# A change to a kernel

A Trainium2 kernel in raw Bass. Each change is traced through the code before it is run; then its result is given, and at the end why.

## The inputs

From the reference program:

~~~python
kernel_name = 'mk_gps_d1_gnn_r8_4f2f99'
~~~

The reference program's inputs, by name, type and shape:

~~~text
x: float32 [12500, 256]
src: int32 [200000]
dst: int32 [200000]
edge_weight: float32 [200000]
L0_gnn_W: float32 [256, 256]
L0_gnn_b: float32 [256]
L0_mix_Wq: float32 [256, 256]
L0_mix_Wkv: float32 [512, 256]
L0_mix_Wproj: float32 [256, 256]
L0_mix_bproj: float32 [256]
L0_ffn_Wg: float32 [256, 8]
L0_ffn_bg: float32 [8]
L0_ffn_bias: float32 [8]
L0_ffn_W1: float32 [8, 256, 512]
L0_ffn_b1: float32 [8, 512]
L0_ffn_W2: float32 [8, 512, 256]
L0_ffn_b2: float32 [8, 256]
~~~

## The kernel

This version passes the check below. Parts that the changes do not touch are left out, as marked.

~~~python
from contextlib import ExitStack
from concourse.bass import DynSlice
class Steps:
    def __init__(self, eng, sem):
        self.eng, self.sem, self.base, self.count = eng, sem, 0, 0
    def done(self, instruction):
        instruction.then_inc(self.sem, 1)
        self.count += 1
    def settle(self):
        self.eng.wait_ge(self.sem, self.base + self.count)
    def mark(self):
        return self.base + self.count
# ... lines 13 to 18 left out
def gps_layer(nc, x, src, dst, edge_weight, gnn_W, gnn_b, mix_Wq, mix_Wkv, mix_Wproj, mix_bproj,
# ... lines 20 to 25 left out
    Offset = bass.IndirectOffsetOnAxis
# ... lines 27 to 34 left out
    EXPERTS, _, HID = ffn_W1.shape
# ... lines 36 to 58 left out
    SET, SETS, RING = 4, 4, 8
    TT = -(-((NG * P + NB * (P - 1)) // P) // SET) * SET
    RSEG = -(-TT // P)
    TC = RSEG * P
    LIST = 1 << (TC * P // G8 + SLOTS // G8 - 1).bit_length()
    PART_MAX = 4
    TSETS = TT // SET
    assert (TSETS // SETS + 1) * SETS * SET <= TC and TSETS % SETS
    TURNS_G = TSETS // SETS
# ... lines 68 to 72 left out
    assert MIX_TURN + 1 + PAIRS < TURNS_G and 2 * PAIRS == NB and MIX_TURN % 2 and RING == 2 * SETS
# ... lines 74 to 97 left out
    with ExitStack() as whole:
        def sem(name):
            return whole.enter_context(nc.semaphore(name))
# ... lines 101 to 183 left out
        records = sb("records", [P, TC, 3], I32, early)
# ... lines 185 to 190 left out
        message = sb("message", [P, SETS, SET, C], F32, early)
        lane = sb("lane", [P, 1], F32, early)
        select = sb("select", [P, 2, SET, P], F32, early)
# ... lines 194 to 239 left out
        xtile_f = sb("xtile_f", [P, 1], F32, route)
        xtile_i = sb("xtile_i", [P, 2, 1], I32, route)
        fxn_t = sb("fxn_t", [P, 2, KC, 2 * P], F32, route)
        logit_t = sb("logit_t", [EXPERTS, 4, 2 * P], F32, route)
        newton_turn = sb("newton_turn", [P, TB], F32, route)
        route.close()
        bank = [whole.enter_context(nc.psum_tensor(f"bank{i}", [P, 512], F32)) for i in range(8)]
        s_const = sem("s_const")
        s_passed = sem("s_passed")
        s_pool = sem("s_pool")
        s_dve = sem("s_dve")
        s_act = sem("s_act")
        s_edges = sem("s_edges")
        s_sources = sem("s_sources")
        s_first_w = sem("s_first_w")
        s_x_group = [sem(f"s_x_group{i}") for i in range(3)]
        s_x_read = sem("s_x_read")
        s_row_scale = sem("s_row_scale")
        s_x_pair = [sem(f"s_x_pair{i}") for i in range(4)]
        s_wload = sem("s_wload")
        s_zeroed = sem("s_zeroed")
        s_blank = sem("s_blank")
        s_block = sem("s_block")
        s_block_dram = sem("s_block_dram")
        s_block_psum = sem("s_block_psum")
        s_block_g = sem("s_block_g")
        s_hots = sem("s_hots")
        s_hots_read = sem("s_hots_read")
        s_counts = sem("s_counts")
        s_rank = sem("s_rank")
        s_words = sem("s_words")
        s_turned = sem("s_turned")
        s_turned_out = sem("s_turned_out")
        s_table_psum = sem("s_table_psum")
        s_tables = sem("s_tables")
        s_rows = [sem(f"s_rows{i}") for i in range(STEP)]
        s_hot_t = sem("s_hot_t")
        s_from_q = sem("s_from_q")
        s_looked = sem("s_looked")
        s_found = sem("s_found")
        s_dest = sem("s_dest")
        s_hot_w = sem("s_hot_w")
        s_placed = sem("s_placed")
        s_placed_out = sem("s_placed_out")
        s_listed = [sem(f"s_listed{i}") for i in range(4)]
        s_late = sem("s_late")
        s_read_back = [sem(f"s_read_back{i}") for i in range(2)]
        s_join_psum = sem("s_join_psum")
        s_joined = sem("s_joined")
        s_back_psum = sem("s_back_psum")
        s_back_out = sem("s_back_out")
        s_records = sem("s_records")
        s_past = sem("s_past")
        s_tile_psum = sem("s_tile_psum")
        s_tile_row = sem("s_tile_row")
        s_wt_psum = sem("s_wt_psum")
        s_wt = sem("s_wt")
        s_var = sem("s_var")
        s_std = sem("s_std")
        s_xn = sem("s_xn")
        s_xt_psum = sem("s_xt_psum")
        s_xt = sem("s_xt")
        s_proj = sem("s_proj")
        s_h_read = sem("s_h_read")
        s_h_out = [sem(f"s_h_out{i}") for i in range(4)]
        s_xt_out = [sem(f"s_xt_out{i}") for i in range(4)]
        s_x_in = [sem(f"s_x_in{i}") for i in range(2)]
        s_xt_in = [sem(f"s_xt_in{i}") for i in range(2)]
        s_k_psum = sem("s_k_psum")
        s_v_psum = sem("s_v_psum")
        s_k_split = sem("s_k_split")
        s_v = sem("s_v")
        s_k = sem("s_k")
        s_ctx = sem("s_ctx")
        s_mixw_psum = sem("s_mixw_psum")
        s_mixw = sem("s_mixw")
        s_q_psum = sem("s_q_psum")
        s_q_split = sem("s_q_split")
        s_q = sem("s_q")
        s_den = sem("s_den")
# ... lines 320 to 326 stand in the diff
        s_added = sem("s_added")
        s_w1 = sem("s_w1")
        s_w2 = sem("s_w2")
        s_table = sem("s_table")
        s_kept = [sem(f"s_kept{i}") for i in range(TURNS)]
        s_fin = sem("s_fin")
        s_logit_psum = sem("s_logit_psum")
        s_logit = sem("s_logit")
        s_gate = sem("s_gate")
        s_gate_read = sem("s_gate_read")
        s_route = sem("s_route")
        s_route_psum = sem("s_route_psum")
        s_rank_out = sem("s_rank_out")
        s_route_done = sem("s_route_done")
        s_xtile_dram = sem("s_xtile_dram")
        s_xtile_row = [sem(f"s_xtile_row{i}") for i in range(2)]
        s_fxn = sem("s_fxn")
        s_sent = [sem(f"s_sent{h}") for h in range(2)]
        s_fx = [sem(f"s_fx{i}") for i in range(UNIT_RING)]
        s_fxt_psum = sem("s_fxt_psum")
        s_fxt = sem("s_fxt")
        s_w1_now = sem("s_w1_now")
        s_split = sem("s_split")
        s_marked = sem("s_marked")
        s_hid_psum = sem("s_hid_psum")
        s_hid = sem("s_hid")
        s_fy_psum = sem("s_fy_psum")
        s_y_read = sem("s_y_read")
        s_fy = sem("s_fy")
        s_y_out = sem("s_y_out")
        fx_end, hid_n = 2 * UNIT_RING * CR, 2 * KH * 2 * P
        fx = acc[:, 0:2 * UNIT_RING, :].rearrange("p (s j) c -> p s j c", j=2)
        hid_t = acc_flat[:, fx_end:fx_end + hid_n].rearrange("p (s k n) -> p s k n", s=2, k=KH)
        w1_now = acc_flat[:, fx_end + hid_n + 4 * C:fx_end + hid_n + 4 * C + 2 * KC * HID].rearrange("p (s n) -> p s n", s=2)
        assert fx_end + hid_n + 4 * C + 2 * KC * HID <= 2 * HALF_BEGIN[1] * CR
        fy = acc_flat[:, fx_end + hid_n:fx_end + hid_n + 4 * C].rearrange("p (s j c) -> p s j c", s=2, j=2)
        table_flat = table[:, :, :].rearrange("p e n -> p (e n)")
        block = whole.enter_context(nc.Block())
        LISTED = [64 * len(range(i, K, 4)) for i in range(4)]
        PARTS = [(0, 1), (1, 5), (5, 9), (9, RSEG)]
        def part_of(k):
            return 1 + sum(b * P <= k * SET for a, b in PARTS)
        x_full = x[0:(NB - 1) * P, :].rearrange("(b p) c -> p b c", p=P)
        x_pairs = x[0:(NB - 2) * P, :].rearrange("(g u p) c -> g p u c", u=2, p=P)
        def load_last_pair(eng, to, signal):
            eng.dma_start(to[:, 0, :], x[(NB - 2) * P:(NB - 1) * P, :]).then_inc(signal, 16)
            eng.dma_start(to[0:LAST, 1, :], x[(NB - 1) * P:N, :]).then_inc(signal, 16)
            eng.dma_start(to[LAST:P, 1, :], x[0:P - LAST, :]).then_inc(signal, 16)
        def pair_of(slot):
            return x_buf[:, slot, :].rearrange("p (u c) -> p u c", u=2)
        BLANK = -(-UX[1] // M)
        N_BLANKS = 2 + 2 * -(-UX[1] // BLANK)
        def blank_units(eng, half, first, end):
            to = x_sorted[half].rearrange("(t j p) c -> j p t c", j=2, p=P)
            for j in range(2):
                eng.dma_start(to[j][:, first:end, :],
                              blank_rows[:, half, j, :].unsqueeze(1).to_broadcast([P, end - first, CR])).then_inc(s_blank, 16)
        STORED = [16 * len(range(i, PAIRS, 4)) for i in range(4)]
        N_SOURCE_LOADS, N_EDGE_LOADS = 3, 6
        TURNED = SEG + -(-SEG // 4)
        BANK_BATCHES = 512 // (2 * GS)
        @block.sync
        def _(sp):
            sp.wait_ge(s_const, 1)
            for tile, arr, signal in ((src_i, src, s_sources), (w_in, edge_weight.bitcast(I32), s_edges), (dst_i, dst, s_edges)):
                whole_rows = FULL_SEG * P * P
                sp.dma_start(tile[:, 0:FULL_SEG, :],
                             arr[0:whole_rows].rearrange("(s p j) -> p s j", p=P, j=P)).then_inc(signal, 16)
                sp.dma_start(tile[0:TAIL_FULL, FULL_SEG, :],
                             arr[whole_rows:whole_rows + TAIL_FULL * P].rearrange("(p j) -> p j", j=P)).then_inc(signal, 16)
                sp.dma_start(tile[TAIL_FULL:TAIL_FULL + 1, FULL_SEG, 0:TAIL_REST],
                             arr[whole_rows + TAIL_FULL * P:E].rearrange("(a j) -> a j", a=1)).then_inc(signal, 16)
            sp.dma_start(gnn_w[:, :, :], gnn_W.rearrange("(k p) n -> p k n", p=P)).then_inc(s_first_w, 16)
            def load_group(j):
                to = x_buf[:, j % 3 * 4:j % 3 * 4 + 4, :]
                if j < XGROUPS - 1:
                    sp.dma_start(to.rearrange("p g (u c) -> p (g u) c", u=2),
                                 x_full[:, XG * j:XG * (j + 1), :]).then_inc(s_x_group[j % 3], 16)
                else:
                    load_last_pair(sp, to[:, 0, :].rearrange("p (u c) -> p u c", u=2), s_x_group[j % 3])
# ... lines 407 to 542 left out
                    load_unit(1, sp.snap(m * 4 + (slot - UX[0])), m * 4 + slot, slot)
        @block.gpsimd
        def _(pool):
            steps = Steps(pool, s_pool)
            pool.memset(src_i[:, SEG - 1, :], NB * P)
            pool.memset(dst_i[:, SEG - 1, :], 0)
            pool.memset(w_in[:, SEG - 1, :], 0).then_inc(s_const, 1)
            steps.done(pool.memset(blank_rows[:, :, :, :], 0.0))
            steps.settle()
            for half in range(2):
                pool.iota(blank_rows[:, half, :, C:C + 1], [[P, 2], [0, 1]], base=2 * P * HALF_BEGIN[1 - half], channel_multiplier=1,
                          allow_small_or_imprecise_dtypes=True)
            pool.memset(zeros_list[:, :], 0.0).then_inc(s_const, 1)
            pool.iota(iota_b[:, :], [[1, NB]], base=0, channel_multiplier=0, allow_small_or_imprecise_dtypes=True)
            pool.iota(iota_q[:, :], [[1, P]], base=0, channel_multiplier=0, allow_small_or_imprecise_dtypes=True)
            pool.iota(row_no[:, :], [[1, 1]], base=0, channel_multiplier=1, allow_small_or_imprecise_dtypes=True)
            pool.iota(slot_group[:, :, :], [[0, STEP], [1, PER]], base=0, channel_multiplier=PER,
                      allow_small_or_imprecise_dtypes=True)
            steps.done(pool.iota(spill_at[:, :, :], [[0, -(-K // 4)], [SLOTS // G8, 4]], base=TC * P // G8, channel_multiplier=0,
                                 allow_small_or_imprecise_dtypes=True))
            steps.done(pool.memset(is_block[:, :], 1.0))
            pool.memset(eps_col[:, :], EPS)
            pool.memset(counts[:, :, :, :], 0.0)
            steps.done(pool.memset(half_mask[:, :], 1.0))
            steps.done(pool.memset(ones_bf[:, :], 1.0))
            steps.done(pool.memset(ident[:, :], 0.0))
            steps.done(pool.memset(tri_f[:, :], 1.0))
            steps.settle()
            pool.affine_select(out=spill_at[:, :, :], in_=spill_at[:, :, :], pattern=[[0, -(-K // 4)], [0, 4]], compare_op=ALU.is_ge,
                               fill=0.0, base=-NB, channel_multiplier=1)
            pool.affine_select(out=is_block[:, :], in_=is_block[:, :], pattern=[[0, 1]], compare_op=ALU.is_ge,
                               fill=0.0, base=NB - 1, channel_multiplier=-1)
            pool.affine_select(out=half_mask[:, 0:1], in_=half_mask[:, 0:1], pattern=[[0, 1]], compare_op=ALU.is_ge,
                               fill=0.0, base=P // 2 - 1, channel_multiplier=-1)
            pool.affine_select(out=tri[:, :], in_=ones_bf[:, :], pattern=[[1, P]], compare_op=ALU.is_gt,
                               fill=0.0, base=0, channel_multiplier=-1)
            pool.affine_select(out=tri_f[:, :], in_=tri_f[:, :], pattern=[[1, P]], compare_op=ALU.is_gt,
                               fill=0.0, base=0, channel_multiplier=-1)
            steps.done(pool.affine_select(out=ident[:, :], in_=ident[:, :], pattern=[[-1, P]], compare_op=ALU.not_equal,
                                          fill=1.0, base=0, channel_multiplier=1))
            steps.settle()
            pool.tensor_copy(ident_s[:, :], ident[:, :])
            pool.affine_select(out=diff_f[:, :], in_=ident[:, :], pattern=[[-1, P]], compare_op=ALU.not_equal,
                               fill=-1.0, base=1, channel_multiplier=1).then_inc(s_const, 1)
            def pass_gate():
                pool.sem_inc(s_passed, 1)
            pool.wait_ge(s_zeroed, 16 * G8)
            for c in range(K):
                pool.wait_ge(s_placed_out, c + 1)
                pool.wait_ge(s_dest, c // STEP + 1)
                pass_gate()
                for i in range(PER):
                    pool.indirect_dma_start(
                        out=lists, out_offset=Offset(ap=dest_i[:, c, i:i + 1], axis=0),
                        in_=placed[:, c % 4, i * G8 * PIECES:(i + 1) * G8 * PIECES], in_offset=None).then_inc(s_listed[c % 4], 16)
            for i in range(4):
                pool.wait_ge(s_listed[i], LISTED[i])
            for slot in range(4):
                pool.wait_ge(s_xt_out[slot], STORED[slot])
                pool.wait_ge(s_h_out[slot], STORED[slot])
            pool.iota(iota_tile[:, :], [[1, TC]], base=0, channel_multiplier=0, allow_small_or_imprecise_dtypes=True)
            steps.done(pool.tensor_copy(ident_bf[:, :], ident[:, :]))
            steps.settle()
            pool.engine_nop().then_inc(s_late, 1)
            pool.iota(iota_n[:, :], [[1, P]], base=0, channel_multiplier=0, allow_small_or_imprecise_dtypes=True)
            pool.iota(lane[:, :], [[1, 1]], base=0, channel_multiplier=1, allow_small_or_imprecise_dtypes=True)
            steps.done(pool.memset(head_mask[:, :], 1.0))
            steps.done(pool.memset(row_ok[:, :, :], 1.0))
            steps.settle()
            pool.affine_select(out=row_ok[:, 1, :], in_=row_ok[:, 1, :], pattern=[[0, P]], compare_op=ALU.is_ge,
                               fill=0.0, base=LAST - 1, channel_multiplier=-1)
            heads = head_mask[:, :].rearrange("p (h d) -> p h d", d=HD)
            steps.done(pool.affine_select(out=heads, in_=heads, pattern=[[-HD, P // HD], [0, HD]],
                                          compare_op=ALU.is_ge, fill=0.0, base=0, channel_multiplier=1))
            steps.settle()
            steps.done(pool.affine_select(out=heads, in_=heads, pattern=[[HD, P // HD], [0, HD]],
                                          compare_op=ALU.is_ge, fill=0.0, base=HD - 1, channel_multiplier=-1))
            steps.settle()
            pool.engine_nop().then_inc(s_late, 1)
            pool.wait_ge(s_first_w, 48)
# ... lines 623 to 634 stand in the diff
                    pool.wait_ge(s_agg, k - SETS + 1)
                gather_set(k)
            pool.wait_ge(s_added, TSETS)
            pool.iota(iota_e[:, 0, :], [[1, EXPERTS]], base=0, channel_multiplier=0, allow_small_or_imprecise_dtypes=True)
            pool.iota(iota_e[:, 1, :], [[1, EXPERTS]], base=-EXPERTS, channel_multiplier=0, allow_small_or_imprecise_dtypes=True)
            pool.iota(table[:, :, C + KH:C + KH + 1], [[1, EXPERTS], [0, 1]], base=-EXPERTS, channel_multiplier=0,
                      allow_small_or_imprecise_dtypes=True)
            pool.iota(iota_x[:, :], [[1, 1]], base=0, channel_multiplier=1,
                      allow_small_or_imprecise_dtypes=True).then_inc(s_const, 1)
            pool.iota(acc[:, :, C:C + 1], [[P, NB], [0, 1]], base=0, channel_multiplier=1, allow_small_or_imprecise_dtypes=True)
            pool.memset(last_ok[:, :], 1.0)
            steps.done(pool.memset(past_end[:, :], float((NB - 1) * P - 2 * P)))
            steps.settle()
            pool.affine_select(out=last_ok[:, :], in_=last_ok[:, :], pattern=[[0, 1]], compare_op=ALU.is_ge,
                               fill=0.0, base=LAST - 1, channel_multiplier=-1).then_inc(s_const, 1)
            steps.done(pool.affine_select(out=past_end[:, :], in_=past_end[:, :], pattern=[[0, 1]], compare_op=ALU.is_ge,
                                          fill=0.0, base=-LAST, channel_multiplier=1))
            steps.settle()
            steps.done(pool.tensor_tensor(acc[:, NB - 1, C:C + 1], acc[:, NB - 1, C:C + 1], past_end[:, :], ALU.subtract))
            steps.settle()
            def send(half, i):
                b, k = 2 * HALF_BEGIN[half] + i // 2, i % 2
                pool.indirect_dma_start(
                    out=x_sorted[half], out_offset=Offset(ap=token_pos[:, b, k:k + 1], axis=0),
                    in_=acc[:, b, :], in_offset=None).then_inc(s_sent[half], 16)
            def add_unit(u, slot, ring):
                pool.wait_ge(s_fy, u + 1)
                if not (isinstance(u, int) and u == 0):
                    pool.wait_ge(s_y_out, u * 32)
                pass_gate()
                for j in range(2):
                    pool.indirect_dma_start(
                        out=out, out_offset=Offset(ap=row_of[:, ring, j:j + 1], axis=0),
                        in_=fy[:, slot, j, :], in_offset=None, compute_op=ALU.add).then_inc(s_y_out, 16)
            pool.wait_ge(s_blank, 16 * N_BLANKS)
            pool.wait_ge(s_route_done, 1)
            pool.wait_ge(s_fxn, HALF_PAIRS[0])
            pass_gate()
            for i in range(4 * HALF_PAIRS[0]):
                gated = i // 2 - BESIDE
                if i % 2 == 0 and 0 < gated <= HALF_PAIRS[1]:
                    pool.wait_ge(s_gate, HALF_PAIRS[0] + gated)
                    pass_gate()
                send(0, i)
            for turn in range(TURNS):
                pool.wait_ge(s_kept[turn], 32 if turn == TURNS - 1 else 16)
            sends, sent = 4 * HALF_PAIRS[1], 0
            for u in range(UX[0]):
                if u == ROUTED:
                    pool.wait_ge(s_route_done, 2)
                    pool.wait_ge(s_fxn, PAIRS)
                    pass_gate()
                while u >= ROUTED and sent < min(sends, AHEAD + sends * (u - ROUTED) // (SPREAD - ROUTED)):
                    send(1, sent)
                    sent += 1
                add_unit(u, u % 2, u % UNIT_RING)
            assert sent == sends
            for slot in range(1, 4):
                add_unit(UX[0] - 1 + slot, slot % 2, slot)
            with pool.Fori(UX[0] // 4 + 1, GROUPS) as m:
                for slot in range(4):
                    add_unit(m * 4 + slot, slot % 2, slot)
            pool.wait_ge(s_y_out, 32 * UXS)
        @block.scalar
        def _(act):
            steps = Steps(act, s_act)
            for r in range(-(-SEG // 4)):
                n = min(4, SEG - 4 * r) * P
                act.wait_ge(s_block_psum, r + 1)
                act.activation(block_g[:, 4 * P * r:4 * P * r + n, :],
                               bank[7 - r % 2][:, 0:n].unsqueeze(2).to_broadcast([P, n, 2]), ACT.Copy).then_inc(s_block_g, 1)
            act.wait_ge(s_const, 3)
            def row_stats(j):
                first, n = XG * j, min(XG, NB - XG * j)
                act.wait_ge(s_x_group[j % 3], 16 * (j // 3 + 1) if j < XGROUPS - 1 else 16 * (j // 3 + 3))
                rows_of = x_buf[:, j % 3 * 4:j % 3 * 4 + 4, :].rearrange("p g (u c) -> p (g u) c", u=2)
                for i in range(n):
                    b = first + i
                    steps.done(act.activation(rows_of[:, i, :], rows_of[:, i, :], ACT.Identity, accum_out=row_sum[:, b:b + 1]))
                steps.settle()
# ... lines 715 to 928 left out
        def _(pe):
# ... lines 930 to 981 left out
                                 rank_g[:, m * GS:(m + 1) * GS].unsqueeze(2).to_broadcast([P, GS, 4]),
                                 start=True, stop=True, skip_group_check=True)
                for c in range(STEP):
                    pe.wait_ge(s_hot_t, m * STEP + c + 1)
                    for g in range(GC):
                        at = 4 * (c * GC + g)
                        nc.tensor.matmul(bank[4][:, at:at + 4], hot_t[0:NB, c, g * P:(g + 1) * P],
                                         place_bf[0:NB, m * STEP + c, g, :, :].rearrange("p h c -> p (h c)"),
                                         start=False, stop=True, skip_group_check=True)
                pe.wait_ge(s_from_q, m + 1)
                for i in range(STEP * PER):
                    c, u = i // PER, i % PER
                    at = C + 3 * i
                    nc.tensor.matmul(bank[4][:, at:at + 3], from_q[:, i, 2:P + 2], jump_bf[:, m * STEP + c, 0:3],
                                     start=True, stop=False, skip_group_check=True)
                    next_run = from_q[:, i - 1, 2:P + 2] if u else from_q[:, i + PER - 1, 1:P + 1]
                    last = nc.tensor.matmul(bank[4][:, at + 2:at + 3], next_run, jump_bf[:, m * STEP + c, 3:4],
                                            start=False, stop=True, skip_group_check=True)
                last.then_inc(s_looked, 1)
            def place(c):
                pe.wait_ge(s_hot_w, c + 1)
                if c >= 2:
                    pe.wait_ge(s_placed_out, c - 1)
                for g in range(GC):
                    last = nc.tensor.matmul(bank[2 + c % 2][:, 0:P], hot_q[:, c % STEP, g, :],
                                            hot_w[:, c % STEP, g, :, :].rearrange("p r w -> p (r w)").bitcast(BF16),
                                            start=(g == 0), stop=(g == GC - 1))
                last.then_inc(s_placed, 1)
            def transpose_rows(g):
                pe.wait_ge(s_xn, g + 1)
                if g >= 2:
                    pe.wait_ge(s_xt, g - 1)
                for k in range(KC):
                    for u in range(2):
                        at = u * C + k * P
                        last = nc.tensor.transpose(bank[5 + g % 2][:, (k * 2 + u) * P:(k * 2 + u + 1) * P],
                                                   x_buf[:, 4 + g % 2, at:at + P], ident[:, :])
                last.then_inc(s_xt_psum, 1)
            def project(g):
                pe.wait_ge(s_xt, g + 1)
                if g >= 2:
                    pe.wait_ge(s_h_read, g - 1)
                for u in range(2):
                    for k in range(KC):
                        at = (k * 2 + u) * P
                        last = nc.tensor.matmul(bank[g % 2][:, u * C:(u + 1) * C], x_buf[:, 6 + g % 4, at:at + P], gnn_w[:, k, :],
                                                start=(k == 0), stop=(k == KC - 1))
                last.then_inc(s_proj, 1)
            pe.wait_ge(s_tables, 4)
            pe.wait_ge(s_turned_out, TURNED)
            pe.wait_ge(s_first_w, 16)
            look(0)
            for m in range(M):
                if m + 1 < M:
                    look(m + 1)
                g = 2 * m
                place(m * STEP)
                transpose_rows(g)
                place(m * STEP + 1)
                project(g)
                if g + 1 < PAIRS:
                    transpose_rows(g + 1)
                place(m * STEP + 2)
                if g + 1 < PAIRS:
                    project(g + 1)
            pe.wait_ge(s_xt, PAIRS)
            pe.wait_ge(s_h_read, PAIRS)
            pe.wait_ge(s_late, 1)
            def join(seg):
                pe.wait_ge(s_read_back[seg % 2], 16 * (seg // 2 + 1))
                if seg >= 2:
                    pe.wait_ge(s_joined, seg - 1)
                for h in range(G8):
                    last = nc.tensor.matmul(bank[6 + seg % 2][:, :], ident_bf[:, :], read_back[:, seg % 2, h, :],
                                            start=(h == 0), stop=(h == G8 - 1))
                last.then_inc(s_join_psum, 1)
            pe.wait_ge(s_past, 1)
            for i in range(-(-TC // 512)):
                n = min(512, TC - 512 * i)
                nc.tensor.matmul(bank[i][0:1, 0:n], ones_bf[0:NB, 0:1], past_tile[0:NB, 512 * i:512 * i + n],
# ... lines 1062 to 1074 stand in the diff
            def turn_weights():
                pe.wait_ge(s_tile_row, -(-TC // 512))
                pe.wait_ge(s_wload, 16 * 3)
                for i in range(4):
                    for k in range(KC):
                        for a in range(2):
                            last = nc.tensor.transpose(bank[i][:, (k * 2 + a) * P:(k * 2 + a + 1) * P],
                                                       w_nat[:, 2 * i + a, k * P:(k + 1) * P], ident[:, :])
                    last.then_inc(s_wt_psum, 1)
            join(0)
            for seg in range(RSEG):
                if seg + 1 < RSEG:
                    join(seg + 1)
                if seg == 5:
                    turn_weights()
                pe.wait_ge(s_joined, seg + 1)
                if seg >= 2:
                    pe.wait_ge(s_back_out, seg - 1)
                for c in range(PIECES):
                    last = nc.tensor.matmul(bank[4 + seg % 2][:, c * P:(c + 1) * P], joined[:, seg % 2, :, c],
                                            ident_bf[:, :], start=True, stop=True)
                last.then_inc(s_back_psum, 1)
                if RSEG - 1 - AHEAD_SETS <= seg < RSEG - 1:
                    if seg == RSEG - 1 - AHEAD_SETS:
                        pe.wait_ge(s_wt, 4)
                    aggregate(seg - (RSEG - 1 - AHEAD_SETS), seg - (RSEG - 1 - AHEAD_SETS), True)
            for k in range(AHEAD_SETS, RING):
                aggregate(k, k, True)
            pe.wait_ge(s_back_out, RSEG)
            pe.wait_ge(s_late, 2)
            def project_kv(half, ps, cols, signal):
                for u in range(2):
                    for k in range(KC):
                        last = nc.tensor.matmul(ps[:, u * C:(u + 1) * C], xt_in[:, half, k, u * P:(u + 1) * P],
                                                w_cat[:, k, cols:cols + C], start=(k == 0), stop=(k == KC - 1))
                last.then_inc(signal, 1)
            def context(first=False):
                for u in range(2):
                    for h in range(KC):
                        at, k_cols = h * (P + 1), act_kq[:, u * C + h * P:u * C + (h + 1) * P]
                        if first and u == 1:
                            nc.tensor.matmul(bank[7][:, at:at + P], k_cols, v_sb[:, u, h, 0:P],
                                             start=False, stop=True, skip_group_check=True)
                            last = nc.tensor.matmul(bank[7][:, at + P:at + P + 1], k_cols, row_ok[:, 1, 0:1],
                                                    start=False, stop=True, skip_group_check=True)
                        else:
                            last = nc.tensor.matmul(bank[7][:, at:at + P + 1], k_cols, v_sb[:, u, h, 0:P + 1],
                                                    start=(first and u == 0 and h == 0), stop=True, skip_group_check=True)
                last.then_inc(s_ctx, 1)
            def aggregate_turn(i, half, first=False):
                for s in range(SETS):
                    slot = half * SETS + s
                    aggregate(i * RING + slot, slot, first)
                    yield s
            def context_turn(i, half, first=False):
                unit = i * 2 + (half - 2)
                for s in aggregate_turn(i, half):
                    if s == 0:
                        pe.wait_ge(s_xt_in[half], i * 16)
                        if not first:
                            pe.wait_ge(s_k_split, unit)
                        project_kv(half, bank[4], 0, s_k_psum)
                    elif s == 1:
                        if not first:
                            pe.wait_ge(s_v, unit)
                        project_kv(half, bank[5], C, s_v_psum)
                    elif s == 3:
                        pe.wait_ge(s_k, unit + 1)
                        pe.wait_ge(s_v, unit + 1)
                        context(first)
            context_turn(1, 0, first=True)
            context_turn(1, 1)
            for i in range(2, MIX_TURN // 2):
                for half in range(2):
                    context_turn(i, half)
            context_turn(MIX_TURN // 2, 0)
            for s in aggregate_turn(MIX_TURN // 2, 1):
                if s == 0:
                    pe.wait_ge(s_mixw, 1)
                    for h in range(KC):
# ... lines 1155 to 1206 left out
            for k in range((MIX_TURN + 1 + PAIRS) * SETS, TSETS):
# ... lines 1208 to 1325 left out
        def _(dve):
# ... lines 1327 to 1380 left out
            for b in range(M):
# ... lines 1382 to 1388 left out
                for _ in range(2):
                    next(other, None)
            for _ in other:
# ... lines 1392 to 1571 left out
            def select_tile(k, j):
                return V.tensor_scalar(select[:, k % 2, j, :], iota_n[:, :], records[:, k * SET + j, 1:2].bitcast(F32),
                                       records[:, k * SET + j, 2:3].bitcast(F32), ALU.is_equal, ALU.mult)
            def add_set(slot, blocks):
                for j in range(SET):
# ... lines 1577 to 1579 left out
                    if j < SET - 1:
# ... lines 1581 to 1583 left out
            block_registers = [dve.alloc_register(f"block{j}") for j in range(SET)]
            def set_turn(k, slot, i, first=False):
                dve.wait_ge(s_records, part_of(k))
                for j in range(SET):
                    made = select_tile(k, j)
                made.then_inc(s_select, 1)
                if not first:
                    blocks = load_offsets(dve, block_registers, tile_row, k * SET - SET, SET, (NB - 1) * CR)
# ... lines 1592 to 1595 left out
            for nth, (a, b) in enumerate(PARTS):
# ... lines 1597 to 1601 left out
                steps.done(V.tensor_single_scalar(records[:, part, 0], w1_i, (1 << 14) - 1, ALU.bitwise_and))
# ... lines 1603 to 1605 left out
                steps.done(V.tensor_copy(records[:, part, 1].bitcast(F32), fa))
# ... lines 1607 to 1613 left out
                steps.done(V.tensor_tensor(records[:, part, 2], fb, fa, ALU.bitwise_or))
                steps.settle()
                steps.done(V.tensor_scalar(fa, records[:, part, 2].bitcast(F32), 0.0, lane[:, 0:1], ALU.is_equal, ALU.mult))
                steps.settle()
                V.tensor_tensor(records[:, part, 0], records[:, part, 0], fa, ALU.max).then_inc(s_records, 1)
# ... lines 1619 to 1667 left out
            def plain_turn(i, half):
                for s in range(SETS):
                    slot = half * SETS + s
# ... lines 1671 to 1709 left out
            def mix_turn(i, half, first=False):
                g = i * 2 + (half - MIX_TURN - 1)
                for slot in plain_turn(i, half):
                    if slot == 0 and not first:
                        add_mix(g - 1, i * RING + half * SETS)
# ... lines 1715 to 1734 left out
            for slot in plain_turn(end // 2, end % 2):
                if slot == 0:
                    add_mix(PAIRS - 1, end * SETS)
            for k in range((end + 1) * SETS, TSETS):
# ... lines 1739 to 1741 left out
            add_set((TSETS - 1) % 2, load_offsets(dve, block_registers, tile_row, TT - SET, SET, (NB - 1) * CR))
# ... lines 1743 to 1893 left out
            for _ in route_half(0):
# ... lines 1895 to 1902 left out
            def route_on(count):
                for _ in range(count):
# ... lines 1905 to 1986 left out
~~~

## The check

Each version is built for the chip and then run in the instruction-level simulator with its race detector on. The run must end, and the outputs must be finite and agree with the reference within bounds. A version can fail by a data race, a semaphore race, a deadlock, NaN or inf, wrong values, a read of memory that it has not written, or a refusal by the build. The simulator fills memory that was never written with NaN and refuses most reads of bytes that still belong to an earlier tile.

## Change 1, to the kernel above

~~~diff
--- before.py
+++ after.py
@@ -320,7 +320,7 @@
         s_qn = sem("s_qn")
         s_mix = sem("s_mix")
         s_mix_added = sem("s_mix_added")
-        s_message = [sem(f"s_message{i}") for i in range(SETS)]
+        s_message = [[sem(f"s_message{i}_{j}") for j in range(SET)] for i in range(SETS)]
         s_acc_made = sem("s_acc_made")
         s_select = sem("s_select")
         s_agg = sem("s_agg")
@@ -623,12 +623,17 @@
             steps.done(pool.tensor_tensor(bias_row[:, :], bias_in[:, 0, :], bias_in[:, 1, :], ALU.add))
             steps.settle()
             pool.engine_nop().then_inc(s_late, 1)
+            def landed(tile):
+                k, j = tile // SET, tile % SET
+                pool.wait_ge(s_message[k % SETS][j], k // SETS * 16 + 16)
             def gather_set(k):
                 pass_gate()
                 for j in range(SET):
+                    if k or j >= 2:
+                        landed(k * SET + j - 2)
                     pool.indirect_dma_start(
                         out=message[:, k % SETS, j, :], out_offset=None, in_=h_table,
-                        in_offset=Offset(ap=records[:, k * SET + j, 0:1], axis=0)).then_inc(s_message[k % SETS], 16)
+                        in_offset=Offset(ap=records[:, k * SET + j, 0:1], axis=0)).then_inc(s_message[k % SETS][j], 16)
             for k in range(TSETS):
                 pool.wait_ge(s_records, part_of(k))
                 if k >= SETS:
@@ -1062,13 +1067,10 @@
                                  start=True, stop=True).then_inc(s_tile_psum, 1)
             def aggregate(k, slot, first=False):
                 pe.wait_ge(s_select, k + 1)
-                if first:
-                    pe.wait_ge(s_message[slot % SETS], slot // SETS * 64 + 64)
-                else:
-                    pe.wait_ge(s_message[slot % SETS], (k - slot % SETS) * 16 + 64)
                 if not (first and slot < 2):
                     pe.wait_ge(s_added, k - 1)
                 for j in range(SET):
+                    pe.wait_ge(s_message[k % SETS][j], k // SETS * 16 + 16)
                     ps = bank[(slot % 2) * 2 + j // 2][:, (j % 2) * C:(j % 2 + 1) * C]
                     last = nc.tensor.matmul(ps, select[:, slot % 2, j, :], message[:, slot % SETS, j, :], start=True, stop=True)
                 last.then_inc(s_agg, 1)
~~~

### Trace

1. The diff, hunk by hunk.
- Hunk 1: `s_message` goes from SETS = 4 semaphores to a 4 by 4 table, `s_message[i][j]`, so 12 more semaphores with names `s_message{i}_{j}`.
- Hunk 2: on the Pool queue a helper `landed(tile)` is added. `gather_set(k)` calls it before each gather except tiles 0 and 1, and each gather now increments `s_message[k % SETS][j]` by 16. Buffers `message`, `records` and `h_table` keep their indices.
- Hunk 3: in `aggregate` on PE the one wait for a whole set is removed, and a wait per tile stands inside the `j` loop. Banks 0 to 3, `select` and `message` keep their indices.

2. Semaphore supply. The Trainium skill gives 256 per NeuronCore. The printed list up to `s_table` counts 106 with `STEP` = 3 (three `place` calls per `m`) and `s_message` as 4. After it come `TURNS` of `s_kept`, ten singles from `s_fin` to `s_xtile_dram`, 2 `s_xtile_row`, `s_fxn`, 2 `s_sent`, `UNIT_RING` of `s_fx` (4 by the slots used in `add_unit`) and 11 singles. That makes about 136 + TURNS before and 148 + TURNS after. `TURNS` is in a line left out. `TURNS` has to fit in what is left, less whatever the system reserves; the growth probably fits.

3. Arithmetic of the gather's counts. Set k, tile j raises `s_message[k % 4][j]` once, as its (k // 4 + 1)-th increment of 16.
- k = 0, j = 0: value 16 on `[0][0]`.
- k = 5, j = 3: second increment on `[1][3]`, value 32. The PE waits `5 // 4 * 16 + 16` = 32.
- Middle, k = 22, j = 1: sixth on `[2][1]`, value 96; the wait is 5 * 16 + 16 = 96.
- Last set, TSETS - 1: the same form holds whatever `TSETS % SETS` is, because k // 4 counts the earlier sets in that slot.
So each wait equals exactly the full sum of all increments issued up to that tile.

4. Do the PE's `k % SETS` and the buffer's `slot % SETS` agree? Printed calls are `aggregate(k, k, True)`, the call in the join loop with k equal to slot, and `aggregate(i * RING + slot, slot, first)`. RING is 8, asserted as `2 * SETS`, so i * 8 + slot leaves slot modulo 4. The old expression `(k - slot % SETS) * 16 + 64` gives 64 per visit under the same congruence: k = 13, slot 5 gave 12 * 16 + 64 = 256, four visits; the new value is 3 * 16 + 16 = 64 on each of four semaphores. The call after `for k in range((MIX_TURN + 1 + PAIRS) * SETS, TSETS)` is left out, as are the turns between. The old formula needed the same congruence there.

5. Is k always a Python integer, so that `k % SETS` can index a list? The printed PE loops are `range` loops. On DVE `part_of(k)` sums comparisons with k, and the gather loop is `for k in range(TSETS)`. A register loop on PE could only sit in the omitted lines; nothing printed points to one in the aggregation.

6. The new Pool waits, by hand.
- k = 0: j = 0 and 1 issue at once. j = 2 waits tile 0, `[0][0]` >= 16; j = 3 waits tile 1, `[0][1]` >= 16.
- k = 1: j = 0 waits tile 2, `[0][2]` >= 16; j = 1 waits tile 3, `[0][3]` >= 16; j = 2 waits tile 4, `[1][0]` >= 16.
- k = 4: j = 0 waits tile 14, which is k' = 3, j' = 2, `[3][2]` >= 16. j = 2 waits tile 16, k' = 4, j' = 0, `[0][0]` >= 32.
Every awaited tile was issued two gathers earlier on this queue, so no wait names a DMA not yet issued. Can such a DMA fail to finish while Pool sits in the wait? The skill's DMA page says DMA engines do not wait on semaphores, and the Q7 cores have emitted the descriptors as part of the issuing instruction. The throttle therefore always releases.

7. Is a cycle possible between Pool, PE and DVE? Pool for set k waits `s_records`, `s_agg` >= k - 3, then its own two-back tiles. PE for set k waits `s_select` >= k + 1, `s_added` >= k - 1, then its tiles. DVE's `s_added` for k - 2 needs `s_agg` of earlier sets. Apart from `s_records`, each of these edges goes to an earlier set, to the same set's `s_select` or to the same set's gather, which needs only sets k - 4 and before. PE now meets `s_added` before the message wait; all these conditions were required before the first matmul previously, so the swap adds no edge. After tile 0 of set k, the remaining tiles need Pool to go on, and Pool needs no result of PE for set k there. No cycle closes.

8. Does the finer PE wait leave a read of `message` unordered? The matmul for j reads `message[:, slot % SETS, j, :]`, the region the gather (k, j) writes, and the wait just above it asks for the full 16 of that DMA. The skill says only the full 16 means that all data has landed. With one semaphore per tile slot, no neighbour's partial increments can fill the count, which is the hazard that page warns of for shared semaphores.

9. The overwrite side. Gather (k + 4, j) follows `pool.wait_ge(s_agg, k + 1)`, and `s_agg` is incremented by the last matmul of set k. Matmuls complete in program order per the TensorE page, so tiles 0 to 2 of that set are read too. `pass_gate()` still follows that wait and precedes every gather.

10. Can two increments satisfy one wait? The second increment on `[s][j]` comes from a DMA issued after `s_agg` for the earlier set, hence after PE passed its wait there. Pool's own landed wait for the earlier value also comes before that issue in its queue. So no later DMA can supply part of an earlier count.

11. The new waits stand between `pass_gate()` and `indirect_dma_start`, where elsewhere the gate comes directly before the transfer or transfers. Could this weaken something? The `landed` wait protects no bytes: the gather's ordering comes from `s_records` and `s_agg`, both ahead of the gate. What the gate serves beyond a count in `s_passed` is not printed, and the Trainium skill does not say a wait may not precede an indirect DMA. It remains a small risk of refusal, with no rule found that forbids it.

12. PSUM. Matmuls j = 0 and 1 share bank `(slot % 2) * 2`, j = 2 and 3 the next. Matmul 0 may now run well before matmul 1. The second `start=True` clears only bits, not tile 0's data, and nothing accumulates. DVE reads after `s_agg`, set by the last matmul, and the reuse two sets later waits `s_added` >= k - 1. For `first` with slot below 2 the wait is skipped as before, after the `s_tile_psum` use of `bank[i]`; tile 0 may now start before tile 3 lands. Does that expose banks 0 to 3 to an earlier reader? `aggregate(0, 0)` stands behind `turn_weights` and `s_wt` >= 4, where the banks' earlier contents were evacuated, and behind `s_tile_row`. These are waits in PE's own stream, so the early start stays ordered.

13. The end. Pool never awaits the last two tiles itself, but `pool.wait_ge(s_added, TSETS)` follows, and that passes only after PE waited for every tile of the last set. Any other user of `s_message` would be in omitted lines; none printed remains.

14. Weighing: no fault found. The riskiest new access is the matmul of tile j starting before its set is complete, and `pe.wait_ge(s_message[k % SETS][j], k // SETS * 16 + 16)` closes it. The residual risks are the semaphore total and unseen calls. The forecast is a pass.

Verdict before the run: it passes the check (chance of passing: 88 in 100).

### Result

The version passed the check. It also gave the right result on a Trainium2 chip.

## Why change 1 passed

A near version failed with a semaphore race:

~~~text
SemaphoreRace: Pool (I-1970) waits for semaphore $195 s_message0 >= 16, which can be met by Pool (I-1964) (incremented it to 16) and also by Pool (I-1967) (incremented it to 32): on hardware the wait may pass after either.
~~~

From that version to this one:

~~~diff
--- before.py
+++ after.py
@@ -321,5 +321,5 @@
         s_mix = sem("s_mix")
         s_mix_added = sem("s_mix_added")
-        s_message = [sem(f"s_message{i}") for i in range(SETS)]
+        s_message = [[sem(f"s_message{i}_{j}") for j in range(SET)] for i in range(SETS)]
         s_acc_made = sem("s_acc_made")
         s_select = sem("s_select")
@@ -626,5 +626,5 @@
             def landed(tile):
                 k, j = tile // SET, tile % SET
-                pool.wait_ge(s_message[k % SETS], k // SETS * 64 + 16 * (j + 1))
+                pool.wait_ge(s_message[k % SETS][j], k // SETS * 16 + 16)
             def gather_set(k):
                 pass_gate()
@@ -634,5 +634,5 @@
                     pool.indirect_dma_start(
                         out=message[:, k % SETS, j, :], out_offset=None, in_=h_table,
-                        in_offset=Offset(ap=records[:, k * SET + j, 0:1], axis=0)).then_inc(s_message[k % SETS], 16)
+                        in_offset=Offset(ap=records[:, k * SET + j, 0:1], axis=0)).then_inc(s_message[k % SETS][j], 16)
             for k in range(TSETS):
                 pool.wait_ge(s_records, part_of(k))
@@ -1068,11 +1068,8 @@
             def aggregate(k, slot, first=False):
                 pe.wait_ge(s_select, k + 1)
-                if first:
-                    pe.wait_ge(s_message[slot % SETS], slot // SETS * 64 + 64)
-                else:
-                    pe.wait_ge(s_message[slot % SETS], (k - slot % SETS) * 16 + 64)
                 if not (first and slot < 2):
                     pe.wait_ge(s_added, k - 1)
                 for j in range(SET):
+                    pe.wait_ge(s_message[k % SETS][j], k // SETS * 16 + 16)
                     ps = bank[(slot % 2) * 2 + j // 2][:, (j % 2) * C:(j % 2 + 1) * C]
                     last = nc.tensor.matmul(ps, select[:, slot % 2, j, :], message[:, slot % SETS, j, :], start=True, stop=True)
~~~

The likeliest break is the new Pool throttle, because it waits for one gather while the next is already in flight. Before tile 2 the code calls `landed(0)`, with tiles 0 and 1 both issued. `then_inc(s_message[k % SETS][j], 16)` keeps it right: tile 1 raises a different semaphore, so 16 on the first one can only mean tile 0.

The near version raised one `s_message[k % SETS]` for all four tiles and waited for `k // SETS * 64 + 16 * (j + 1)`, which is 16 for tile 0. Its message matches: I-1964 took `s_message0` to 16, I-1967 to 32, and I-1970 waits for 16. These are likely the gathers of tiles 0 and 1 and the `landed(0)` wait. The rule is in the message, and the DMA page gives the cause: the 16 engines post separately, so two DMAs in flight on one semaphore can fill a count together.

The original kernel also shared a semaphore, but its printed waits ask for whole sets, such as 64, and the next set in that slot is issued only after `pool.wait_ge(s_agg, k - SETS + 1)`. That same line now keeps a second increment of one semaphore behind PE's `pe.wait_ge(s_message[k % SETS][j], k // SETS * 16 + 16)`.

The trace in hindsight. The forecast was right. Steps 8 and 10 decided it: one semaphore per tile slot, and no later DMA able to supply part of an earlier count. One phrase is too narrow: in step 7, "needs only sets k - 4 and before" holds for PE's results, but `landed` also makes the gathers of set k wait for the last two of set k - 1, an edge to an earlier set that closes no cycle. Recounted: 106 semaphores up to `s_table`, 30 more besides `TURNS`, `landed` naming tile 14 at k = 4, j = 0, and 96 for k = 22. Step 2 guessed at `TURNS`; the build settles that the total fits. Steps 4, 5, 7 and 12 leaned on left-out callers, `add_set`, or the unprinted values of `RSEG` and `AHEAD_SETS`. Step 6 inferred when descriptors are emitted. The pass and the right chip result settle step 11's doubt about a wait after `pass_gate()`.

To carry over. When a throttle is added that waits for one DMA while later ones are in flight, check that each later DMA that raises the awaited semaphore is ordered after the wait, or after the increments that the wait counts. A wait for the total of a closed batch may share a semaphore; a wait for part of it, with the rest ordered neither after that part nor after the wait, may not.
